# A change to a kernel

A Trainium2 kernel in raw Bass. Each change is traced through the code before it is run; then its result is given, and at the end why.

## The inputs

From the reference program:

~~~python
kernel_name = 'mk_decoder_preln_d1_seqx_r2_efd7c8'
~~~

The reference program's inputs, by name, type and shape:

~~~text
x: float32 [4, 1024, 512]
ctx_1024: float32 [4, 1024, 512]
L0_attn_Wq: float32 [512, 512]
L0_attn_bq: float32 [512]
L0_attn_Wk: float32 [512, 512]
L0_attn_bk: float32 [512]
L0_attn_Wv: float32 [512, 512]
L0_attn_bv: float32 [512]
L0_attn_Wf: float32 [512, 512]
L0_attn_bf: float32 [512]
L0_xattn_Wq_w: float32 [512, 512]
L0_xattn_Wq_b: float32 [512]
L0_xattn_Wk_w: float32 [512, 512]
L0_xattn_Wk_b: float32 [512]
L0_xattn_Wv_w: float32 [512, 512]
L0_xattn_Wv_b: float32 [512]
L0_xattn_Wo_w: float32 [512, 512]
L0_xattn_Wo_b: float32 [512]
L0_xattn_pos_emb: float32 [32, 64]
L0_ffn_ln_g: float32 [512]
L0_ffn_ln_b: float32 [512]
L0_ffn_bn_g: float32 [512]
L0_ffn_bn_b: float32 [512]
L0_ffn_bn_mean: float32 [512]
L0_ffn_bn_var: float32 [512]
L0_ffn_Wr: float32 [512, 8]
L0_ffn_br: float32 [8]
L0_ffn_W_down: float32 [8, 512, 64]
L0_ffn_b_down: float32 [8, 64]
L0_ffn_W_up: float32 [8, 64, 512]
L0_ffn_b_up: float32 [8, 512]
~~~

## The kernel

This version passes the check below. Parts that the changes do not touch are left out, as marked.

~~~python
from contextlib import ExitStack
import concourse.bass as bass
from concourse import mybir
F32 = mybir.dt.float32
U32 = mybir.dt.uint32
ALU = mybir.AluOpType
ACT = mybir.ActivationFunctionType
AX = mybir.AxisListType
B, SEQ, D = 4, 1024, 512
ROWS = B * SEQ
ROW_TILES = ROWS // 128
KT = D // 128
HEADS, DH = 16, 32
A_HEADS = B * HEADS
A_SCALE = 8.0
E, H = 8, 64
N_LOADS = 15
EPS = 1e-5
# ... lines 19 to 25 stand in the diff
def allocators(nc, ctx):
    sems = []
    def sb(name, shape, dt=F32):
        return ctx.enter_context(nc.sbuf_tensor(name, shape, dt))
    def ps(name, shape, dt=F32):
        return ctx.enter_context(nc.psum_tensor(name, shape, dt))
    def sem(name, at_first=0):
        sems.append((ctx.enter_context(nc.semaphore(name)), at_first))
        return sems[-1][0]
# ... lines 35 to 46 left out
def slots(sem, name, at_first=1):
# ... lines 48 to 56 left out
def norm_measure(nc, dve, t, x, j, rows):
# ... lines 58 to 62 left out
    nc.vector.tensor_scalar(t["mv"][x][:, 1:2], t["mv"][x][:, 1:2], EPS, None, ALU.add).then_inc(t["s_var"][x], 1)
# ... lines 64 to 66 left out
def norm_scale(nc, dve, t, x, j, out, rows):
# ... lines 68 to 70 left out
    return nc.vector.tensor_scalar(out, rows, t["mv"][x][:, 0:1], t["rstd"][x][:, 0:1], ALU.subtract, ALU.mult)
def build_memory_projections(nc, ctx_t, wk_t, bk, wv_t, bv, k_heads, v_heads):
    with ExitStack() as ctx:
        sb, ps, sem, sems = allocators(nc, ctx)
        wk, wv = (sb(f"m_w{n}", [128, KT, D]) for n in "kv")
        bk_row, bv_row = (sb(f"m_b{n}", [1, D]) for n in "kv")
        ones = sb("m_ones", [1, 512])
        tokens = sb("m_tokens", [128, KT, SEQ])
        out_sb = [sb(f"m_out{n}", [128, 512]) for n in range(4)]
        acc = [ps(f"m_acc{n}", [128, 512]) for n in range(4)]
        s_w, s_ones, s_tokens, s_used = sem("m_w"), sem("m_ones"), sem("m_tokens"), sem("m_used", 1)
# ... lines 82 to 87 left out
        def _(sp):
            for dst, src in ((wk, wk_t), (wv, wv_t)):
                sp.dma_start(dst[:, :, :], src.rearrange("(k p) n -> p k n", p=128)).then_inc(s_w, 16)
            for dst, src in ((bk_row, bk), (bv_row, bv)):
                sp.dma_start(dst[:, :], src.rearrange("(a n) -> a n", a=1)).then_inc(s_w, 16)
            with sp.Fori(0, B) as b:
                sp.wait_ge(s_used, b + 1)
                sp.dma_start(tokens[:, :, :], ctx_t[bass.ds(b, 1)].rearrange("a (k p) t -> (a p) k t", p=128))\
                    .then_inc(s_tokens, 16)
                for g in range(GROUPS):
                    n = g % 4
                    sp.wait_ge(s_sb[n], 4 * b + g // 4 + 2)
                    if g < 8:
                        f, half = g // 2, g % 2
                        dst = k_heads[bass.ds(b, 1), f * 128:(f + 1) * 128, half * 512:(half + 1) * 512]
                        sp.dma_start(dst.rearrange("a p t -> (a p) t"), out_sb[n][:, :]).then_inc(s_out[n], 16)
                    else:
                        dst = v_heads[bass.ds(b * HEADS, HEADS), :, g - 8, :]
# ... lines 106 to 110 left out
        def _(pe):
            pe.wait_ge(s_w, 64)
            pe.wait_ge(s_ones, 1)
            with pe.Fori(0, B) as b:
                pe.wait_ge(s_tokens, 16 * (b + 1))
                for g in range(GROUPS):
                    n = g % 4
                    pe.wait_ge(s_sb[n], 4 * b + g // 4 + 1)
                    for k in range(KT):
                        if g < 8:
                            f, half = g // 2, g % 2
                            nc.tensor.matmul(acc[n][:, :], wk[:, k, f * 128:(f + 1) * 128],
                                             tokens[:, k, half * 512:(half + 1) * 512], start=(k == 0), stop=False)
# ... lines 124 to 127 left out
                    if g < 8:
                        mm = nc.tensor.matmul(acc[n][:, :], bk_row[:, f * 128:(f + 1) * 128], ones[:, :],
                                              start=False, stop=True)
                    else:
                        mm = nc.tensor.matmul(acc[n][:, :], ones[:, 0:128], bv_row[:, :], start=False, stop=True)
                    mm.then_inc(s_acc[n], 1)
                pe.wait_ge(s_acc[(GROUPS - 1) % 4], 4 * (b + 1))
                pe.sem_inc(s_used, 1)
        def drain(eng, copy, mine):
            with eng.Fori(0, B) as b:
                for g in mine:
                    n = g % 4
                    eng.wait_ge(s_acc[n], 4 * b + g // 4 + 1)
                    eng.wait_ge(s_out[n], 16 * (4 * b + g // 4 + 1))
                    copy(out_sb[n][:, :], acc[n][:, :]).then_inc(s_sb[n], 1)
        @block.vector
        def _(dve):
            nc.vector.memset(ones[:, :], 1.0).then_inc(s_ones, 1)
# ... lines 146 to 152 left out
def row_tile(a, j, x):
    return a[bass.ds((2 * j + x) * 128, 128), :]
def build_self_projections(nc, x_rows, wq, bq, wk, bk, wv, bv, xn_rows, q_heads, k_heads, v_heads, ident_dram):
    with ExitStack() as ctx:
        sb, ps, sem, sems = allocators(nc, ctx)
        w = {n: sb(f"s_w{n}", [128, KT, D]) for n in "qkv"}
        brow = {n: sb(f"s_b{n}", [1, D]) for n in "qkv"}
        ones = sb("s_ones", [1, 128])
        ident = sb("s_ident", [128, 128])
# ... lines 162 to 166 left out
        s_w, s_ones = sem("s_wload"), sem("s_ones")
        s_xn, s_turn, s_xT, s_mm, s_evq, s_evk, s_evv = (
            slots(sem, f"s_s{n}") for n in ("xn", "turn", "xT", "mm", "evq", "evk", "evv"))
        s_x, s_xnout, s_outq, s_outk, s_outv = (dma_slots(sem, f"s_s{n}") for n in ("x", "xnout", "outq", "outk", "outv"))
        norm = norm_buffers(sb, sem, "s_n")
        block = open_block(nc, ctx, sems)
        @block.sync
        def _(sp):
            sp.dma_start(ident[:, :], ident_dram).then_inc(s_w, 16)
            for n, a in (("q", wq), ("k", wk), ("v", wv)):
                sp.dma_start(w[n][:, :, :], a.rearrange("(k p) n -> p k n", p=128)).then_inc(s_w, 16)
            for n, a in (("q", bq), ("k", bk), ("v", bv)):
                sp.dma_start(brow[n][:, :], a.rearrange("(a n) -> a n", a=1)).then_inc(s_w, 16)
            with sp.Fori(0, ROW_TILES // 2) as j:
# ... lines 181 to 186 left out
                for x in range(2):
                    head = 4 * j + 2 * x
# ... lines 189 to 238 left out
        def _(pe):
            pe.wait_ge(s_w, 16 * 7)
            pe.wait_ge(s_ones, 1)
            with pe.Fori(0, ROW_TILES // 2) as j:
                for x in range(2):
                    pe.wait_ge(s_xn[x], j + 2)
                    pe.wait_ge(s_xT[x], j + 1)
                    for k in range(KT):
                        mm = nc.tensor.transpose(turn_ps[x][:, k, :], xn[x][:, k * 128:(k + 1) * 128], ident[:, :])
# ... lines 248 to 272 left out
def build_self_attention(nc, q_heads, k_heads, v_heads, reach, ident_dram):
    with ExitStack() as ctx:
        sb, ps, sem, sems = allocators(nc, ctx)
        ident = sb("a_ident", [128, 128])
        qs = [sb(f"a_q{s}", [DH, 2, QT]) for s in range(2)]
        ks = [sb(f"a_k{s}", [DH, SEQ]) for s in range(2)]
        vs = [sb(f"a_v{s}", [128, 8, DH]) for s in range(2)]
        probs = [sb(f"a_probs{x}", [128, SEQ]) for x in range(2)]
        pt = [sb(f"a_pt{x}", [128, 8, QT]) for x in range(2)]
        rowmax, bias, den, rden = ([sb(f"a_{n}{x}", [128, 1]) for x in range(2)] for n in ("max", "bias", "den", "rden"))
        o_sb = [sb(f"a_o{x}", [128, DH]) for x in range(2)]
        score_ps = [ps(f"a_score{x}", [128, 2, 512]) for x in range(2)]
        pt_ps = ps("a_ptps", [128, 8, QT])
        o_ps = [ps(f"a_ops{x}", [128, 512]) for x in range(2)]
        s_const = sem("a_const")
        s_qk, s_v = slots(sem, "a_qk", 0), slots(sem, "a_vload", 0)
        (s_scored, s_max, s_bias, s_exp, s_turned, s_kept_a, s_kept_d, s_pv, s_rden, s_norm) = (
            sem(f"a_s{n}") for n in ("scored", "max", "bias", "exp", "turned", "kept_a", "kept_d", "pv", "rden", "norm"))
        s_out = dma_slots(sem, "a_out")
        block = open_block(nc, ctx, sems)
        n_pairs = A_HEADS * 4
        last = n_pairs - 1
        def pairs(eng, step):
            step(0, 0)
            with eng.Fori(0, (n_pairs - 2) // 2) as j:
                step(2 * j + 1, 1)
                step(2 * j + 2, 0)
            step(last, 1)
        def early(i, n=1):
            return isinstance(i, int) and i < n
# ... lines 303 to 305 left out
            def load(i, s):
                if not early(i, 2):
                    sp.wait_ge(s_scored, 2 * i - 2)
                head = i // 4
                sp.dma_start(qs[s][:, :, :], q_heads[bass.ds(head, 1), :, bass.ds((i % 4) * 2 * QT, 2 * QT)]
                             .rearrange("a d (x q) -> (a d) x q", x=2)).then_inc(s_qk[s], 16)
                sp.dma_start(ks[s][:, :], k_heads[bass.ds(head, 1)].rearrange("a d t -> (a d) t")).then_inc(s_qk[s], 16)
                if not early(i, 2):
                    sp.wait_ge(s_pv, 2 * i - 2)
                sp.dma_start(vs[s][:, :, :], v_heads[bass.ds(head, 1)].rearrange("a p c d -> (a p) c d")).then_inc(s_v[s], 16)
            pairs(sp, load)
        @block.tensor
        def _(pe):
            pe.wait_ge(s_const, 16)
            def scores(i, s, x):
# ... lines 321 to 325 left out
                for n in range(2):
                    mm = nc.tensor.matmul(score_ps[x][:, n, :], qs[s][:, x, :], ks[s][:, n * 512:(n + 1) * 512],
                                          start=True, stop=True)
                mm.then_inc(s_scored, 1)
            def turn(i, x):
                g = 2 * i + x
                pe.wait_ge(s_exp, g + 1)
                if not early(g):
                    pe.wait_ge(s_kept_a, g)
                    pe.wait_ge(s_kept_d, g)
                for c in range(8):
                    mm = nc.tensor.transpose(pt_ps[:, c, :], probs[x][:, c * 128:(c + 1) * 128], ident[:, :])
                mm.then_inc(s_turned, 1)
            def values(i, s, x):
                g = 2 * i + x
                pe.wait_ge(s_kept_a, g + 1)
                pe.wait_ge(s_kept_d, g + 1)
                if x == 0:
                    pe.wait_ge(s_v[s], 16 * (i // 2 + 1))
                if x or not early(i):
                    pe.wait_ge(s_norm, g if x else g - 1)
                for c in range(8):
                    mm = nc.tensor.matmul(o_ps[x][:, 0:DH], pt[x][:, c, :], vs[s][:, c, :], start=(c == 0), stop=(c == 7))
                mm.then_inc(s_pv, 1)
            def step(i, s):
                first, final = early(i), isinstance(i, int) and i == last
                scores(i, s, 1)
                if not first:
                    values(i - 1, 1 - s, 1)
                turn(i, 0)
                if not final:
                    scores(i + 1, 1 - s, 0)
                values(i, s, 0)
                turn(i, 1)
# ... lines 360 to 363 left out
        def _(dve):
# ... lines 365 to 372 left out
            def keep(i, x):
                g = 2 * i + x
                dve.wait_ge(s_turned, g + 1)
                if not early(i):
                    dve.wait_ge(s_pv, g - 1)
                nc.vector.tensor_copy(pt[x][:, 0:4, :], pt_ps[:, 0:4, :]).then_inc(s_kept_d, 1)
            def norm(i, x):
                g = 2 * i + x
                dve.wait_ge(s_exp, g + 1)
                if x or not early(i):
                    dve.wait_ge(s_norm, g if x else g - 1)
                nc.vector.reciprocal(rden[x][:, :], den[x][:, :]).then_inc(s_rden, 1)
                dve.wait_ge(s_pv, g + 1)
                dve.wait_ge(s_rden, g + 1)
                dve.wait_ge(s_out[x], 32 * i + 16)
                nc.vector.tensor_scalar(o_sb[x][:, :], o_ps[x][:, 0:DH], rden[x][:, 0:1], None, ALU.mult).then_inc(s_norm, 1)
            def step(i, s):
                first, final = early(i), isinstance(i, int) and i == last
                peak(i, 1)
                keep(i, 0)
                if not first:
                    norm(i - 1, 1)
                if not final:
                    peak(i + 1, 0)
                keep(i, 1)
                norm(i, 0)
# ... lines 399 to 402 left out
        def _(act):
            def expo(i, x):
                g = 2 * i + x
                act.wait_ge(s_bias, g + 1)
                if not early(i):
                    act.wait_ge(s_turned, g - 1)
                    act.wait_ge(s_rden, g - 1)
                nc.scalar.activation(probs[x][:, :], score_ps[x][:, :, :].rearrange("p a b -> p (a b)"), ACT.Exp,
                                     bias=bias[x][:, :], scale=A_SCALE, accum_out=den[x][:, :]).then_inc(s_exp, 1)
            def keep(i, x):
                g = 2 * i + x
                act.wait_ge(s_turned, g + 1)
                if not early(i):
                    act.wait_ge(s_pv, g - 1)
                nc.scalar.copy(pt[x][:, 4:8, :], pt_ps[:, 4:8, :]).then_inc(s_kept_a, 1)
            def send(i, x):
                g = 2 * i + x
                act.wait_ge(s_norm, g + 1)
                for half in range(2):
                    act.dma_start(reach(i, x, half), o_sb[x][half * 64:(half + 1) * 64, :]).then_inc(s_out[x], 16)
            def step(i, s):
                first, final = early(i), isinstance(i, int) and i == last
                expo(i, 1)
                keep(i, 0)
                if not first:
                    send(i - 1, 1)
                if not final:
                    expo(i + 1, 0)
                keep(i, 1)
                send(i, 0)
            expo(0, 0)
            pairs(act, step)
            send(last, 1)
            for x in range(2):
                act.wait_ge(s_out[x], 32 * n_pairs + 16)
# ... lines 438 to 440 left out
def build_self_output(nc, ctx_rows, xn_rows, x_rows, wf, bf, wq_t, bq, x1_rows, q_heads, ident_dram):
    with ExitStack() as ctx:
        sb, ps, sem, sems = allocators(nc, ctx)
        w_f, w_q = sb("o_wf", [128, KT, D]), sb("o_wq", [128, KT, D])
        bf_row, bq_row = sb("o_bf", [1, D]), sb("o_bq", [1, D])
        ones, ident = sb("o_ones", [1, 128]), sb("o_ident", [128, 128])
# ... lines 447 to 449 left out
        s_w, s_ones = sem("o_w"), sem("o_ones")
        s_sum, s_cn, s_turn, s_cT, s_f, s_x1, s_x1n, s_turn2, s_x1T, s_q, s_qsb = (
            slots(sem, f"o_s{n}") for n in ("sum", "cn", "turn", "cT", "f", "x1", "x1n", "turn2", "x1T", "q", "qsb"))
# ... lines 453 to 456 left out
        def _(sp):
            sp.dma_start(ident[:, :], ident_dram).then_inc(s_w, 16)
            for dst, a in ((w_f, wf), (w_q, wq_t)):
                sp.dma_start(dst[:, :, :], a.rearrange("(k p) n -> p k n", p=128)).then_inc(s_w, 16)
            for dst, a in ((bf_row, bf), (bq_row, bq)):
                sp.dma_start(dst[:, :], a.rearrange("(a n) -> a n", a=1)).then_inc(s_w, 16)
            with sp.Fori(0, ROW_TILES // 2) as j:
# ... lines 464 to 472 left out
                for x in range(2):
                    sp.wait_ge(s_qsb[x], j + 2)
                    t = 2 * j + x
                    dst = q_heads[bass.ds(t // 8, 1), :, bass.ds((t % 8) * 128, 128)]
# ... lines 477 to 482 left out
        def _(dve):
            nc.vector.memset(ones[:, :], 1.0).then_inc(s_ones, 1)
            with dve.Fori(0, ROW_TILES // 2) as j:
                for x in range(2):
                    dve.wait_ge(s_att[x], 32 * (j + 1) + 16)
                    nc.vector.tensor_tensor(att[x][:, :], att[x][:, :], xn[x][:, :], ALU.add).then_inc(s_sum[x], 1)
# ... lines 489 to 493 left out
                for x in range(2):
# ... lines 495 to 497 left out
                    nc.vector.tensor_tensor(x1[x][:, :], f_ps[x][:, :, :].rearrange("p k n -> p (k n)"), xr[x][:, :], ALU.add)\
# ... lines 499 to 505 left out
        def _(act):
            with act.Fori(0, ROW_TILES // 2) as j:
# ... lines 508 to 524 left out
        def _(pe):
            pe.wait_ge(s_w, 16 * 5)
            pe.wait_ge(s_ones, 1)
            with pe.Fori(0, ROW_TILES // 2) as j:
                for x in range(2):
                    pe.wait_ge(s_cn[x], j + 2)
                    pe.wait_ge(s_cT[x], j + 1)
                    for k in range(KT):
                        mm = nc.tensor.transpose(turn_ps[x][:, k, :], cn[x][:, k * 128:(k + 1) * 128], ident[:, :])
                    mm.then_inc(s_turn[x], 1)
                for x in range(2):
# ... lines 536 to 540 left out
                    nc.tensor.matmul(dst, ones[:, :], bf_row[:, :], start=False, stop=True).then_inc(s_f[x], 1)
                for x in range(2):
                    pe.wait_ge(s_x1n[x], j + 2)
                    pe.wait_ge(s_x1T[x], j + 1)
                    for k in range(KT):
                        mm = nc.tensor.transpose(turn2_ps[x][:, k, :], x1n[x][:, k * 128:(k + 1) * 128], ident[:, :])
                    mm.then_inc(s_turn2[x], 1)
                for x in range(2):
                    pe.wait_ge(s_x1T[x], j + 2)
                    pe.wait_ge(s_qsb[x], j + 1)
                    for o in range(4):
# ... lines 552 to 554 left out
                        mm = nc.tensor.matmul(q_ps[x][:, o, :], bq_row[:, o * 128:(o + 1) * 128], ones[:, :],
                                              start=False, stop=True)
                    mm.then_inc(s_q[x], 1)
# ... lines 558 to 560 left out
def build_cope_attention(nc, n_pairs, q_heads, k_heads, v_heads, pos_emb, reach, ident_dram):
    with ExitStack() as ctx:
        sb, ps, sem, sems = allocators(nc, ctx)
        ident = sb("c_ident", [128, 128])
        emb = sb("c_emb", [D_HEAD, NPOS])
        qs = [sb(f"c_q{s}", [D_HEAD, 2, QT]) for s in range(2)]
        ks = [sb(f"c_k{s}", [D_HEAD, SEQ]) for s in range(2)]
# ... lines 568 to 578 stand in the diff
        negmax = [sb(f"c_neg{x}", [128, 1]) for x in range(2)]
        den = [sb(f"c_den{x}", [128, 1]) for x in range(2)]
        rden = [sb(f"c_rden{x}", [128, 1]) for x in range(2)]
        o_sb = [sb(f"c_o{x}", [128, D_HEAD]) for x in range(2)]
        score_ps = ps("c_score_ps", [128, 2, 512])
        table_ps = ps("c_table_ps", [128, 512])
        o_ps = ps("c_o_ps", [128, 512])
        mask_ps = ps("c_mask_ps", [128, SEQ])
        pt_ps = ps("c_pt_ps", [128, 8, QT])
        s_const = sem("c_const")
        s_qk = slots(sem, "c_qk", 0)
        s_v = slots(sem, "c_v", 0)
        s_scored = sem("c_scored")
        s_tabled = sem("c_tabled")
        s_taken = sem("c_taken")
        s_scan = sem("c_scan")
        s_copy = sem("c_copy")
# ... lines 596 to 601 stand in the diff
        s_z = sem("c_z")
        s_neg = sem("c_neg")
        s_exp = slots(sem, "c_exp")
        s_rden = slots(sem, "c_rden")
        s_turned = sem("c_turned")
        s_ptcopy = sem("c_ptcopy", 1)
        s_pv = sem("c_pv", 1)
        s_norm = slots(sem, "c_norm")
        s_out = dma_slots(sem, "c_out")
        s_pos, s_mask, s_base, s_base1, s_pick1, s_mask2 = (
            slots(sem, f"c_{n}", 0) for n in ("pos", "mask", "base", "base1", "pick1", "mask2"))
        s_pad = sem("c_pad")
# ... lines 614 to 624 stand in the diff
        def bits(mask):
            return mask.bitcast(U32)
        def window(l, x):
            b = LEVELS[l]
            w = win[x][2] if l == NL - 1 else win[x][l % 2]
            return w[:, :].rearrange("p (j e) -> p j e", e=2 * b)
        @block.sync
        def _(sp):
            sp.dma_start(ident[:, :], ident_dram).then_inc(s_const, 16)
            sp.dma_start(emb[:, :], pos_emb).then_inc(s_const, 16)
            def load(i, s, n):
                if not early(i, 2):
                    sp.wait_ge(s_scored, 2 * i - 2)
                head = i // 4
                sp.dma_start(qs[s][:, :, :], q_heads[bass.ds(head, 1), :, bass.ds((i % 4) * 2 * QT, 2 * QT)]
                             .rearrange("a d (x q) -> (a d) x q", x=2)).then_inc(s_qk[s], 16)
                sp.dma_start(ks[s][:, :], k_heads[bass.ds(head, 1)].rearrange("a d t -> (a d) t")).then_inc(s_qk[s], 16)
                if not early(i, 2):
                    sp.wait_ge(s_pv, 2 * i - 1)
                sp.dma_start(vs[s][:, :, :], v_heads[bass.ds(head, 1)].rearrange("a p c d -> (a p) c d")).then_inc(s_v[s], 16)
            load(0, 0, 0)
            with sp.Fori(0, (n_pairs - 2) // 2) as j:
                load(2 * j + 1, 1, j)
                load(2 * j + 2, 0, j + 1)
            load(last, 1, 0)
        @block.tensor
        def _(pe):
            pe.wait_ge(s_const, 32)
            def scores(i, s, x):
                g = 2 * i + x
                if x == 0:
                    pe.wait_ge(s_qk[s], 32 * (i // 2 + 1))
                if not early(g):
                    pe.wait_ge(s_taken, g)
                for n in range(2):
                    mm = nc.tensor.matmul(score_ps[:, n, :], qs[s][:, x, :], ks[s][:, n * 512:(n + 1) * 512],
                                          start=True, stop=True)
                mm = nc.tensor.matmul(table_ps[:, 0:NPOS], qs[s][:, x, :], emb[:, :], start=True, stop=True)
                mm.then_inc(s_scored, 1)
            def turn(i, s, x):
                g = 2 * i + x
# ... lines 666 to 672 stand in the diff
                pe.wait_ge(s_ptcopy, g + 2)
                if x == 0:
                    pe.wait_ge(s_v[s], 16 * (i // 2 + 1))
                if x == 0 and not early(i):
                    pe.wait_ge(s_norm[0], i + 1)
                    pe.wait_ge(s_norm[1], i + 1)
                for c in range(8):
                    mm = nc.tensor.matmul(o_ps[:, x * D_HEAD:(x + 1) * D_HEAD], pt[:, c, :], vs[s][:, c, :],
# ... lines 681 to 710 stand in the diff
                nc.scalar.activation(table[x][:, 0:NPOS], table_ps[:, 0:NPOS], ACT.Copy).then_inc(s_taken, 1)
            def spread(i, l, x):
                at = 2 * NL * i + 2 * l + x
                if l == 0:
                    act.wait_ge(s_taken, 2 * i + x + 1)
# ... lines 716 to 737 stand in the diff
                act.wait_ge(s_turned, g + 1)
                act.wait_ge(s_pv, g + 1)
                nc.scalar.activation(pt[:, :, :], pt_ps[:, :, :], ACT.Copy).then_inc(s_ptcopy, 1)
            def norm(i, x):
                g = 2 * i + x
                act.wait_ge(s_pv, 2 * i + 3)
                act.wait_ge(s_rden[x], i + 2)
                act.wait_ge(s_out[x], 16 * (i + 1))
                nc.scalar.activation(o_sb[x][:, :], o_ps[:, x * D_HEAD:(x + 1) * D_HEAD], ACT.Copy, scale=rden[x][:, :])\
                    .then_inc(s_norm[x], 1)
# ... lines 748 to 778 stand in the diff
        def _(dve):
# ... lines 780 to 807 stand in the diff
                    mask = bits(r1).unsqueeze(2).to_broadcast([128, n, 2 * b])
                    data = table[x][:, b:3 * b].unsqueeze(1).to_broadcast([128, n, 2 * b])
                    dve.sem_inc(s_held, 1)
                    nc.vector.copy_predicated(out, mask, data).then_inc(s_pick, 1)
                    return
# ... lines 813 to 827 stand in the diff
                dve.wait_ge(s_copy, 2 * NL * i + 2 * l + x + 1)
                dve.sem_inc(s_held, 1)
                nc.vector.copy_predicated(
                    o4, bits(mask_ps[:, 0:n]).rearrange("p (j s) -> p j s", s=2).unsqueeze(3).to_broadcast([128, n // 2, 2, 2 * b]),
                    upw[:, :, b:3 * b].unsqueeze(2).to_broadcast([128, n // 2, 2, 2 * b])).then_inc(s_pick1[x], 1)
                dve.wait_ge(s_base1[x], at)
                dve.wait_ge(s_pick1[x], at)
                nc.vector.scalar_tensor_tensor(out=r2, in0=p2[:, :, 1, 0], scalar=float(2 * b), in1=up[:, :],
                                               op0=ALU.subtract, op1=ALU.is_ge).then_inc(s_mask2[x], 1)
                dve.wait_ge(s_mask2[x], at)
                nc.vector.scalar_tensor_tensor(out=h2[:, :, 1], in0=r2, scalar=float(b), in1=h2[:, :, 1],
                                               op0=ALU.mult, op1=ALU.add).then_inc(s_leaf if l == NL - 1 else s_base[x], 1)
                nc.vector.copy_predicated(o4[:, :, 1, :], bits(r2).unsqueeze(2).to_broadcast([128, n // 2, 2 * b]),
                                          upw[:, :, 2 * b:4 * b]).then_inc(s_pick, 1)
            def total(i, s, x):
# ... lines 843 to 851 stand in the diff
            def recip(i, x):
                g = 2 * i + x
                dve.wait_ge(s_exp[x], i + 2)
# ... lines 855 to 897 stand in the diff
        sb, ps, sem, sems = allocators(nc, ctx)
        w_o = sb("r_wo", [128, KT, D])
        bo_row, ones, ident = sb("r_bo", [1, D]), sb("r_ones", [1, 128]), sb("r_ident", [128, 128])
        gain, shift = sb("r_gain", [128, D]), sb("r_shift", [128, D])
        att, aT, x1, x2, y, z, zT = ([sb(f"r_{n}{x}", [128, D]) for x in range(2)] for n in (
# ... lines 903 to 905 left out
        s_w, s_ones = sem("r_w"), sem("r_ones")
        s_turn, s_aT, s_f, s_x2, s_y, s_zn, s_zg, s_z, s_added, s_turn2, s_zT = (
            slots(sem, f"r_s{n}") for n in ("turn", "aT", "f", "x2", "y", "zn", "zg", "z", "added", "turn2", "zT"))
# ... lines 909 to 914 left out
        def _(sp):
            sp.dma_start(ident[:, :], ident_dram).then_inc(s_w, 16)
            sp.dma_start(w_o[:, :, :], wo_t.rearrange("(k p) n -> p k n", p=128)).then_inc(s_w, 16)
            sp.dma_start(bo_row[:, :], bo.rearrange("(a n) -> a n", a=1)).then_inc(s_w, 16)
            for dst, a in ((gain, ln_g), (shift, ln_b)):
                sp.dma_start(dst[:, :], a.rearrange("(a n) -> a n", a=1).to_broadcast([128, D])).then_inc(s_w, 16)
            with sp.Fori(0, B) as b:
                with sp.Fori(0, PER) as jj:
# ... lines 923 to 931 left out
                    for x in range(2):
                        sp.wait_ge(s_zT[x], j + 2)
                        dst = z_t[bass.ds(b, 1), :, bass.ds((2 * jj + x) * 128, 128)]
# ... lines 935 to 937 left out
                sp.dma_start(z_sums[bass.ds(b, 1)].rearrange("a p n -> (a p) n"), zsum[:, :]).then_inc(s_sumout, 16)
# ... lines 939 to 943 left out
        def _(dve):
            nc.vector.memset(ones[:, :], 1.0).then_inc(s_ones, 1)
            dve.wait_ge(s_w, 16 * 5)
            with dve.Fori(0, B) as b:
                dve.wait_ge(s_sumout, 16 * (b + 1))
                nc.vector.memset(zsum[:, :], 0.0).then_inc(s_zero, 1)
                with dve.Fori(0, PER) as jj:
                    j = b * PER + jj
                    for x in range(2):
# ... lines 953 to 955 left out
                        nc.vector.tensor_tensor(x2[x][:, :], f_ps[x][:, :, :].rearrange("p k n -> p (k n)"), x1[x][:, :], ALU.add)\
# ... lines 957 to 963 left out
                    for x in range(2):
                        norm_scale(nc, dve, n2, x, j, y[x][:, :], y[x][:, :]).then_inc(s_zn[x], 1)
                        dve.wait_ge(s_zn[x], j + 2)
                        nc.vector.tensor_tensor(y[x][:, :], y[x][:, :], gain[:, :], ALU.mult).then_inc(s_zg[x], 1)
                        dve.wait_ge(s_zg[x], j + 2)
                        dve.wait_ge(s_turn2[x], j + 1)
                        nc.vector.tensor_tensor(z[x][:, :], y[x][:, :], shift[:, :], ALU.add).then_inc(s_z[x], 1)
                        dve.wait_ge(s_z[x], j + 2)
# ... lines 972 to 976 left out
                        nc.vector.tensor_tensor(zsum[:, :], zsum[:, :], z[x][:, :], ALU.add).then_inc(s_added[x], 1)
        @block.scalar
        def _(act):
            with act.Fori(0, ROW_TILES // 2) as j:
# ... lines 981 to 992 left out
        def _(pe):
            pe.wait_ge(s_w, 16 * 5)
            pe.wait_ge(s_ones, 1)
            with pe.Fori(0, ROW_TILES // 2) as j:
                for x in range(2):
                    pe.wait_ge(s_att[x], 16 * (j + 2))
                    pe.wait_ge(s_aT[x], j + 1)
                    for k in range(KT):
                        mm = nc.tensor.transpose(turn_ps[x][:, k, :], att[x][:, k * 128:(k + 1) * 128], ident[:, :])
                    mm.then_inc(s_turn[x], 1)
                for x in range(2):
# ... lines 1004 to 1008 left out
                    nc.tensor.matmul(dst, ones[:, :], bo_row[:, :], start=False, stop=True).then_inc(s_f[x], 1)
                for x in range(2):
                    pe.wait_ge(s_z[x], j + 2)
                    pe.wait_ge(s_zT[x], j + 1)
                    for k in range(KT):
                        mm = nc.tensor.transpose(turn2_ps[x][:, k, :], z[x][:, k * 128:(k + 1) * 128], ident[:, :])
                    mm.then_inc(s_turn2[x], 1)
# ... lines 1016 to 1018 left out
def build_experts(nc, z_sums, bn_g, bn_b, bn_mean, bn_var, wr, br, w_down, b_down, w_up, b_up, z_t, x2_rows, out_rows, ident_dram):
    with ExitStack() as ctx:
        sb, ps, sem, sems = allocators(nc, ctx)
        ident = sb("e_ident", [128, 128])
        zs = sb("e_zs", [128, B, D])
        ones = sb("e_ones", [128, 128])
# ... lines 1025 to 1029 left out
        logits, mx, negmx, ex, total, pick = (sb(f"e_{n}", [B, m]) for n, m in (
            ("logits", E), ("mx", 1), ("negmx", 1), ("ex", E), ("total", 1), ("pick", 2 * E + 1)))
        order, first = sb("e_order", [B, E]), sb("e_first", [B, 1])
# ... lines 1033 to 1044 left out
        s_in, s_ones, s_mean, s_dve, s_pe, s_act, s_order = (sem(f"e_s{n}") for n in ("in", "ones", "mean", "dve", "pe", "act", "order"))
# ... lines 1046 to 1049 left out
        HALVES = SEQ // 512
        @block.sync
        def _(sp):
            one = lambda a: a.rearrange("(a n) -> a n", a=1)
            with nc.allow_non_contiguous_dma(reason="vectors of 512 as columns"):
                loads = [(ident[:, :], ident_dram), (zs[:, :, :], z_sums.rearrange("b p n -> p b n")),
# ... lines 1056 to 1063 left out
            for b in range(B):
                for n in range(HALVES):
# ... lines 1066 to 1069 left out
                    at = b * SEQ + n * 512
                    sp.dma_start(xr[n][:, :, :], x2_rows[at:at + 512, :].rearrange("(c p) n -> p c n", p=128))\
                        .then_inc(s_xr[n], 16)
                for n in range(HALVES):
                    at = b * SEQ + n * 512
# ... lines 1075 to 1217 left out
    x_rows, out_rows, ident = a["x"].rearrange("b s d -> (b s) d"), a["out"].rearrange("b s d -> (b s) d"), a["ident"]
# ... lines 1219 to 1223 left out
        head = i // 4
# ... lines 1225 to 1264 left out
~~~

## The check

Each version is built for the chip and then run in the instruction-level simulator with its race detector on. The run must end, and the outputs must be finite and agree with the reference within bounds. A version can fail by a data race, a semaphore race, a deadlock, NaN or inf, wrong values, a read of memory that it has not written, or a refusal by the build. The simulator fills memory that was never written with NaN and refuses most reads of bytes that still belong to an earlier tile.

## Change 1, to the kernel above

~~~diff
--- before.py
+++ after.py
@@ -19,7 +19,7 @@
 D_HEAD = DH
 NPOS = 64
 QT = 128
-LEVELS = [32, 16, 8, 4, 2, 1]
+LEVELS = [32, 16, 8, 4, 2]
 NL = len(LEVELS)
 PAD = 96
 SCALE = 1.0 / float(DH) ** 0.5
@@ -568,11 +568,17 @@
         vs = [sb(f"c_v{s}", [128, 8, D_HEAD]) for s in range(2)]
         table = [sb(f"c_table{x}", [128, PAD]) for x in range(2)]
         gate2 = [sb(f"c_gate{x}", [128, SEQ]) for x in range(2)]
-        pos = [sb(f"c_pos{x}", [128, SEQ]) for x in range(2)]
+        pos = [[sb(f"c_pos{s}{x}", [128, SEQ]) for x in range(2)] for s in range(2)]
         logit = [[sb(f"c_logit{s}{x}", [128, SEQ]) for x in range(2)] for s in range(2)]
         win = [[sb(f"c_win{x}{n}", [128, 2 * SEQ]) for n in range(3)] for x in range(2)]
         base = [[sb(f"c_base{x}{l}", [128, SEQ // b]) for l, b in enumerate(LEVELS)] for x in range(2)]
-        interp = [sb(f"c_interp{x}", [128, SEQ]) for x in range(2)]
+        interp = [sb(f"c_interp{x}", [128, SEQ // 2, 2]) for x in range(2)]
+        past1 = [sb(f"c_past1{x}", [128, SEQ // 2, 2]) for x in range(2)]
+        past2 = [sb(f"c_past2{x}", [128, SEQ // 2]) for x in range(2)]
+        slope = [sb(f"c_slope{x}", [128, SEQ // 2, 3]) for x in range(2)]
+        bend = [sb(f"c_bend{x}", [128, SEQ // 2, 2]) for x in range(2)]
+        knot = sb("c_knot", [128, 2])
+        probs = [sb(f"c_probs{x}", [128, SEQ]) for x in range(2)]
         pt = sb("c_pt", [128, 8, QT])
         ones = sb("c_ones", [128, 1])
         rowmax = [sb(f"c_max{x}", [128, 1]) for x in range(2)]
@@ -596,6 +602,8 @@
         s_pick = sem("c_pick")
         s_leaf = sem("c_leaf")
         s_w = sem("c_w")
+        s_past = sem("c_past")
+        s_start = sem("c_start")
         s_pool = sem("c_pool")
         s_read = sem("c_read")
         s_cope = sem("c_cope")
@@ -614,11 +622,13 @@
         s_held = sem("c_held")
         block = open_block(nc, ctx, sems)
         last = n_pairs - 1
-        def pairs(eng, step, before=None, after=None):
+        def pairs(eng, step):
             step(0, 0)
-            with eng.Fori(0, (n_pairs - 2) // 2) as j:
+            step(1, 1)
+            with eng.Fori(1, n_pairs // 2 - 1) as j:
+                step(2 * j, 0)
                 step(2 * j + 1, 1)
-                step(2 * j + 2, 0)
+            step(last - 1, 0)
             step(last, 1)
         def early(i, n=1):
             return isinstance(i, int) and i < n
@@ -666,7 +676,7 @@
                 pe.wait_ge(s_exp[x], i + 2)
                 pe.wait_ge(s_ptcopy, g + 1)
                 for c in range(8):
-                    mm = nc.tensor.transpose(pt_ps[:, c, :], logit[s][x][:, c * 128:(c + 1) * 128], ident[:, :])
+                    mm = nc.tensor.transpose(pt_ps[:, c, :], probs[x][:, c * 128:(c + 1) * 128], ident[:, :])
                 mm.then_inc(s_turned, 1)
             def values(i, s, x):
                 g = 2 * i + x
@@ -681,30 +691,33 @@
                                           start=(c == 0), stop=(c == 7))
                 mm.then_inc(s_pv, 1)
             def step(i, s):
-                first, final = early(i), isinstance(i, int) and i == last
-                for x in range(2):
+                final = isinstance(i, int) and i == last
+                for x in range(2):
+                    if not early(i, 2):
+                        turn(i - 2, s, x)
+                        values(i - 2, s, x)
                     if not final:
                         scores(i + 1, 1 - s, x)
-                    if not first:
-                        turn(i - 1, 1 - s, x)
-                        values(i - 1, 1 - s, x)
             scores(0, 0, 0)
             scores(0, 0, 1)
             pairs(pe, step)
-            for x in range(2):
-                turn(last, 1, x)
-                values(last, 1, x)
+            for i in (last - 1, last):
+                for x in range(2):
+                    turn(i, i % 2, x)
+                    values(i, i % 2, x)
         @block.scalar
         def _(act):
-            def take(i, s, x):
+            def take_gate(i, x):
                 g = 2 * i + x
                 act.wait_ge(s_scored, g + 1)
                 if not early(i):
                     act.wait_ge(s_scan, g - 1)
                 nc.scalar.activation(gate2[x][:, :], score_ps[:, :, :].rearrange("p a b -> p (a b)"), ACT.Tanh, scale=0.5 * SCALE)\
                     .then_inc(s_tabled, 1)
+            def take_logits(i, s, x):
+                g = 2 * i + x
                 if not early(i, 2):
-                    act.wait_ge(s_pv, g - 2)
+                    act.wait_ge(s_z, g - 3)
                 nc.scalar.activation(logit[s][x][:, :], score_ps[:, :, :].rearrange("p a b -> p (a b)"), ACT.Copy, scale=SCALE)
                 if not early(i):
                     act.wait_ge(s_pick, 2 * NL * (i - 1) + x + 1)
@@ -716,22 +729,26 @@
                 if not (early(i) and l == 0):
                     act.wait_ge(s_pick, at - 1)
                 if l == NL - 1 and not early(i):
-                    act.wait_ge(s_cope, 2 * (i - 1) + x + 1)
+                    act.wait_ge(s_start, 2 * (i - 1) + x + 1)
                 b = LEVELS[l]
                 out = window(l, x)
                 if l == 0:
                     if early(i) and x == 0:
-                        act.wait_ge(s_pad, 1)
+                        act.wait_ge(s_pad, 5)
                     src = table[x][:, 0:2 * b].unsqueeze(1).to_broadcast([128, SEQ // b, 2 * b])
                     nc.scalar.activation(out, src, ACT.Copy).then_inc(s_copy, 1)
                 else:
                     src = window(l - 1, x)[:, :, 0:2 * b].unsqueeze(2).to_broadcast([128, SEQ // b // 2, 2, 2 * b])
                     nc.scalar.activation(out.rearrange("p (j s) e -> p j s e", s=2), src, ACT.Copy).then_inc(s_copy, 1)
-            def expo(i, s, x):
+            def past(i, x):
+                act.wait_ge(s_w, 2 * i + x + 1)
+                nc.scalar.activation(past1[x][:, :, :], interp[x][:, :, :], ACT.Relu, bias=knot[:, 0:1])
+                nc.scalar.activation(past2[x][:, :], interp[x][:, :, 1], ACT.Relu, bias=knot[:, 1:2]).then_inc(s_past, 1)
+            def expo(i, x):
                 g = 2 * i + x
                 act.wait_ge(s_neg, g + 1)
                 act.wait_ge(s_rden[x], i + 1)
-                nc.scalar.activation(logit[s][x][:, :], logit[s][x][:, :], ACT.Exp, bias=negmax[x][:, :],
+                nc.scalar.activation(probs[x][:, :], probs[x][:, :], ACT.Exp, bias=negmax[x][:, :],
                                      accum_out=den[x][:, :]).then_inc(s_exp[x], 1)
             def keep(i, x):
                 g = 2 * i + x
@@ -748,31 +765,40 @@
                 act.wait_ge(s_norm[x], i + 2)
                 act.dma_start(reach(i, x), o_sb[x][:, :]).then_inc(s_out[x], 16)
             def step(i, s):
-                first, final = early(i), isinstance(i, int) and i == last
+                final = isinstance(i, int) and i == last
                 for l in range(NL):
                     for x in range(2):
                         spread(i, l, x)
-                    if l == 2 and not first:
+                    if l == 0 and not early(i):
                         for x in range(2):
-                            expo(i - 1, 1 - s, x)
-                    if l in (3, 4):
-                        x = l - 3
-                        if not first:
-                            keep(i - 1, x)
-                        if not final:
-                            take(i + 1, 1 - s, x)
-                if not first:
+                            past(i - 1, x)
+                    if l == 1 and not early(i, 2):
+                        for x in range(2):
+                            expo(i - 2, x)
+                    if l in (2, 3) and not early(i, 2):
+                        keep(i - 2, l - 2)
+                    if l == 2 and not final:
+                        take_gate(i + 1, 0)
+                        take_logits(i + 1, 1 - s, 0)
+                if not early(i, 2):
                     for x in range(2):
-                        norm(i - 1, x)
-            take(0, 0, 0)
-            take(0, 0, 1)
+                        norm(i - 2, x)
+                if not final:
+                    take_gate(i + 1, 1)
+                    take_logits(i + 1, 1 - s, 1)
+            for x in range(2):
+                take_gate(0, x)
+                take_logits(0, 0, x)
             pairs(act, step)
             for x in range(2):
-                expo(last, 1, x)
-            for x in range(2):
-                keep(last, x)
-            for x in range(2):
-                norm(last, x)
+                past(last, x)
+            for i in (last - 1, last):
+                for x in range(2):
+                    expo(i, x)
+                for x in range(2):
+                    keep(i, x)
+                for x in range(2):
+                    norm(i, x)
             for x in range(2):
                 act.wait_ge(s_out[x], 16 * (n_pairs + 1))
         @block.vector
@@ -780,28 +806,30 @@
             nc.vector.memset(ones[:, :], 1.0).then_inc(s_pad, 1)
             for x in range(2):
                 nc.vector.memset(table[x][:, NPOS:PAD], 0.0).then_inc(s_pad, 1)
-            dve.wait_ge(s_pad, 3)
-            def positions(i, x):
+            for n in range(2):
+                nc.vector.memset(knot[:, n:n + 1], -1.0 - n).then_inc(s_pad, 1)
+            dve.wait_ge(s_pad, 5)
+            def positions(i, s, x):
                 g = 2 * i + x
                 dve.wait_ge(s_tabled, g + 1)
-                if not early(i):
-                    dve.wait_ge(s_w, g - 1)
-                nc.vector.tensor_tensor_scan(pos[x][:, :], gate2[x][:, :], ones[:, 0:1].to_broadcast([128, SEQ]), 0.0,
+                if not early(i, 2):
+                    dve.wait_ge(s_w, g - 3)
+                nc.vector.tensor_tensor_scan(pos[s][x][:, :], gate2[x][:, :], ones[:, 0:1].to_broadcast([128, SEQ]), 0.0,
                                              ALU.add, ALU.add).then_inc(s_scan, 1)
                 dve.wait_ge(s_scan, g + 1)
-                nc.vector.tensor_scalar(pos[x][:, :], pos[x][:, :], 0.5, float(NPOS - 1), ALU.mult, ALU.min)\
+                nc.vector.tensor_scalar(pos[s][x][:, :], pos[s][x][:, :], 0.5, float(NPOS - 1), ALU.mult, ALU.min)\
                     .then_inc(s_pos[x], 1)
-            def search(i, l, x):
+            def search(i, s, l, x):
                 b = LEVELS[l]
                 n = SEQ // b
                 here, out = base[x][l], window(l, x)
-                at = 5 * i + l
+                at = (NL - 1) * i + l
                 if not (early(i) and l == 0 and x == 0):
                     dve.wait_ge(s_pick, 2 * NL * i + 2 * l + x)
                 if l == 0:
                     dve.wait_ge(s_pos[x], i + 1)
                     r1 = mask_ps[:, 0:n]
-                    nc.vector.tensor_scalar(r1, pos[x][:, 0:SEQ:b], float(b), None, ALU.is_ge).then_inc(s_mask[x], 1)
+                    nc.vector.tensor_scalar(r1, pos[s][x][:, 0:SEQ:b], float(b), None, ALU.is_ge).then_inc(s_mask[x], 1)
                     dve.wait_ge(s_mask[x], NL * i + 1)
                     nc.vector.tensor_scalar(here[:, :], r1, float(b), None, ALU.mult).then_inc(s_base[x], 1)
                     dve.wait_ge(s_copy, 2 * NL * i + x + 1)
@@ -813,15 +841,15 @@
                 up, upw = base[x][l - 1], window(l - 1, x)
                 upb = up[:, :].unsqueeze(2).to_broadcast([128, n // 2, 2])
                 r1 = mask_ps[:, 0:n].rearrange("p (j s) -> p j s", s=2)
-                r2 = mask_ps[:, 0:n // 2]
-                p2 = pos[x][:, :].rearrange("p (j s b) -> p j s b", s=2, b=b)
+                r2 = mask_ps[:, 512:512 + n // 2]
+                p2 = pos[s][x][:, :].rearrange("p (j s b) -> p j s b", s=2, b=b)
                 h2 = here[:, :].rearrange("p (j s) -> p j s", s=2)
                 o4 = out.rearrange("p (j s) e -> p j s e", s=2)
                 dve.wait_ge(s_base[x], at)
                 nc.vector.scalar_tensor_tensor(out=r1, in0=p2[:, :, :, 0], scalar=float(b), in1=upb,
                                                op0=ALU.subtract, op1=ALU.is_ge).then_inc(s_mask[x], 1)
                 if l == NL - 1 and not early(i):
-                    dve.wait_ge(s_cope, 2 * (i - 1) + x + 1)
+                    dve.wait_ge(s_w, 2 * (i - 1) + x + 1)
                 dve.wait_ge(s_mask[x], NL * i + l + 1)
                 nc.vector.scalar_tensor_tensor(out=h2, in0=r1, scalar=float(b), in1=upb, op0=ALU.mult, op1=ALU.add)\
                     .then_inc(s_base1[x], 1)
@@ -843,9 +871,10 @@
                 g = 2 * i + x
                 dve.wait_ge(s_cope, g + 1)
                 dve.wait_ge(s_taken, g + 1)
-                dve.wait_ge(s_exp[x], i + 1)
+                if not early(i):
+                    dve.wait_ge(s_turned, g - 1)
                 dve.sem_inc(s_held, 1)
-                nc.vector.tensor_tensor_reduce(logit[s][x][:, :], interp[x][:, :], logit[s][x][:, :], 1.0, -3.0e38,
+                nc.vector.tensor_tensor_reduce(probs[x][:, :], interp[x][:, :, :].rearrange("p j s -> p (j s)"), logit[s][x][:, :], 1.0, -3.0e38,
                                                ALU.add, ALU.max, rowmax[x][:, :]).then_inc(s_z, 1)
                 dve.wait_ge(s_z, g + 1)
                 nc.vector.tensor_scalar(negmax[x][:, :], rowmax[x][:, :], -1.0, None, ALU.mult).then_inc(s_neg, 1)
@@ -855,43 +884,67 @@
                 dve.wait_ge(s_norm[x], i + 1)
                 nc.vector.reciprocal(rden[x][:, :], den[x][:, :]).then_inc(s_rden[x], 1)
             def step(i, s):
-                first = early(i)
-                for x in range(2):
-                    positions(i, x)
+                for x in range(2):
+                    positions(i, s, x)
                 for l in range(NL):
                     for x in range(2):
-                        search(i, l, x)
-                    if l == 1 and not first:
+                        search(i, s, l, x)
+                    if l == 2 and not early(i):
+                        total(i - 1, 1 - s, 0)
+                    if l == 3 and not early(i, 2):
                         for x in range(2):
-                            total(i - 1, 1 - s, x)
-                    if l == 4 and not first:
-                        for x in range(2):
-                            recip(i - 1, x)
+                            recip(i - 2, x)
+                if not early(i):
+                    total(i - 1, 1 - s, 1)
             pairs(dve, step)
+            total(last, 1, 0)
             for x in range(2):
-                total(last, 1, x)
+                recip(last - 1, x)
+            total(last, 1, 1)
             for x in range(2):
                 recip(last, x)
         @block.gpsimd
         def _(pool):
-            def leaf(i, s, x):
-                g = 2 * i + x
-                u = base[x][NL - 1]
-                w2 = win[x][2][:, :].rearrange("p (t e) -> p t e", e=2)
+            half = [128, SEQ // 2, 2]
+            def distance(i, s, x):
+                g = 2 * i + x
                 pool.wait_ge(s_leaf, g + 1)
-                nc.gpsimd.tensor_tensor(u[:, :], pos[x][:, :], u[:, :], ALU.subtract).then_inc(s_w, 1)
-                pool.wait_ge(s_pick, 2 * NL * i + 2 * (NL - 1) + x + 1)
                 if not early(i):
                     pool.wait_ge(s_z, g - 1)
-                nc.gpsimd.tensor_tensor(interp[x][:, :], w2[:, :, 1], w2[:, :, 0], ALU.subtract).then_inc(s_pool, 1)
-                pool.wait_ge(s_w, g + 1)
-                pool.wait_ge(s_pool, 2 * g + 1)
-                nc.gpsimd.tensor_tensor(interp[x][:, :], interp[x][:, :], u[:, :], ALU.mult).then_inc(s_pool, 1)
-                pool.wait_ge(s_pool, 2 * g + 2)
-                nc.gpsimd.tensor_tensor(interp[x][:, :], interp[x][:, :], w2[:, :, 0], ALU.add).then_inc(s_cope, 1)
+                nc.gpsimd.tensor_tensor(interp[x][:, :, :], pos[s][x][:, :].rearrange("p (j s) -> p j s", s=2),
+                                        base[x][NL - 1][:, :].unsqueeze(2).to_broadcast(half), ALU.subtract).then_inc(s_w, 1)
+            def bends(i, x):
+                g = 2 * i + x
+                v = window(NL - 1, x)
+                pool.wait_ge(s_pick, 2 * NL * i + 2 * (NL - 1) + x + 1)
+                nc.gpsimd.tensor_tensor(slope[x][:, :, :], v[:, :, 1:4], v[:, :, 0:3], ALU.subtract).then_inc(s_pool, 1)
+                pool.wait_ge(s_pool, 6 * g + 1)
+                nc.gpsimd.tensor_tensor(bend[x][:, :, :], slope[x][:, :, 1:3], slope[x][:, :, 0:2], ALU.subtract)\
+                    .then_inc(s_pool, 1)
+            def weigh(i, x):
+                g = 2 * i + x
+                v = window(NL - 1, x)
+                pool.wait_ge(s_past, g + 1)
+                nc.gpsimd.tensor_tensor(interp[x][:, :, :], interp[x][:, :, :], slope[x][:, :, 0:1].to_broadcast(half), ALU.mult)\
+                    .then_inc(s_pool, 1)
+                pool.wait_ge(s_pool, 6 * g + 3)
+                nc.gpsimd.tensor_tensor(interp[x][:, :, :], interp[x][:, :, :], v[:, :, 0:1].to_broadcast(half), ALU.add)\
+                    .then_inc(s_start, 1)
+                nc.gpsimd.tensor_tensor(past1[x][:, :, :], past1[x][:, :, :], bend[x][:, :, 0:1].to_broadcast(half), ALU.mult)\
+                    .then_inc(s_pool, 1)
+                nc.gpsimd.tensor_tensor(past2[x][:, :], past2[x][:, :], bend[x][:, :, 1], ALU.mult).then_inc(s_pool, 1)
+                pool.wait_ge(s_start, g + 1)
+                pool.wait_ge(s_pool, 6 * g + 5)
+                nc.gpsimd.tensor_tensor(interp[x][:, :, :], interp[x][:, :, :], past1[x][:, :, :], ALU.add).then_inc(s_pool, 1)
+                pool.wait_ge(s_pool, 6 * g + 6)
+                nc.gpsimd.tensor_tensor(interp[x][:, :, 1], interp[x][:, :, 1], past2[x][:, :], ALU.add).then_inc(s_cope, 1)
             def step(i, s):
-                leaf(i, s, 0)
-                leaf(i, s, 1)
+                distance(i, s, 0)
+                bends(i, 0)
+                distance(i, s, 1)
+                weigh(i, 0)
+                bends(i, 1)
+                weigh(i, 1)
             pairs(pool, step)
 def build_cross_output(nc, att_rows, x1_rows, wo_t, bo, ln_g, ln_b, x2_rows, z_t, z_sums, ident_dram):
     with ExitStack() as ctx:
~~~

### Trace

1. Hunks in order.
- `LEVELS` loses its 1, so NL = 5.
- Buffers: `pos` becomes [s][x]; `interp` is reshaped; `past1`, `past2`, `slope`, `bend`, `knot`, `probs` are new; `base` shrinks.
- Semaphores `s_past`, `s_start` are new.
- `pairs` now runs steps 0, 1, a loop, then last-1 and last.
- PE: `turn` reads `probs`; `step(i)` turns pair i-2 and interleaves with `scores(i + 1, ...)`.
- ACT: `take` is split; `past` is new; `expo` works on `probs`; `step` is reordered.
- DVE: `positions` and `search` take s; `r2` moves to mask_ps 512 and up; `total` writes `probs`.
- Pool: `leaf` becomes `distance`, `bends`, `weigh`.
- The SP loads are not changed.

2. Space. The listed tiles come to roughly 165,000 bytes per partition: win 49152, pos and logit 16384 each, slope 12288, and interp, past1, bend, probs, gate2, ks 8192 each are the bulk. The Trainium skill's SBUF page gives about 208 KiB usable, so there is ample room.

3. Does the arithmetic still hold with blocks of two? At b = 2 the window has four entries v0..v3. The first position has d < 2 and the second, one gate later, d < 3. The sum v0 + d·slope0 + relu(d-1)·bend0 + relu(d-2)·bend1 is the piecewise line, and the last term is needed only for s = 1, which `interp[x][:, :, 1]` gives. `knot` is set to -1 and -2 with `-1.0 - n`. At d = 1 from base 62 the padding terms vanish. Values agree.

4. DVE counts. `s_base` gets one at l = 0 and one at each of l = 1..3, so four per pair; `at = (NL - 1) * i + l` asks 4i+1 at l = 1 and 4i+4 at l = 4. `s_base1`, `s_pick1` and `s_mask2` also get four. `s_mask` gets five against `NL * i + l + 1`. `s_pad` gets 1+2+2 = 5. All match.

5. Is `r2` in range? At l = 4, n = 512, so columns 512 to 767 of a 1024-wide tile; at l = 1 they are 512 to 543. It is in the second bank, read once per instruction with an SBUF partner.

6. Pool counts. Order per step is bends(g), weigh(g), then the next g. Slope is 6g+1, bend 6g+2, the first product 6g+3, the two `past` products 6g+4 and 6g+5, the sum 6g+6. The waits 6g+1, 6g+3, 6g+5, 6g+6 each cover what the next instruction reads. All operands are in SBUF, so GpSimd may take them.

7. Reuse of the new buffers. `past(i, x)` overwrites `past1` after `s_w >= 2i+x+1`; that distance waited for `s_z >= g - 1`, hence total(i-1, x), which waited for the `s_cope` of that pair. The old reader is closed. `probs[x]` is rewritten in `total` after `dve.wait_ge(s_turned, g - 1)`, which covers turn(i-1, x). `pos[s][x]` waits `s_w >= g - 3`, the distance of pair i-2. `logit[s][x]` waits `s_z >= g - 3`, total(i-2, x). The last-level window waits `s_start`, after both pool reads of it.

8. Now the loads against the new PE order, since `s_pv` moved one pair later. SP runs `load(i)`: wait `s_scored >= 2 * i - 2`, issue q and k, then `sp.wait_ge(s_pv, 2 * i - 1)`, then issue v, then `load(i+1)`. `s_pv = sem("c_pv", 1)` starts at 1: `keep` for g = 0 waits `s_pv >= 1` before any values. Thus `s_pv >= 2i-1` needs 2i-2 values, the last being values(i-2, 1).

9. First trips by hand.
- load(0) and load(1) have no waits; s_qk[0] = 32, s_qk[1] = 32.
- PE does scores(0,0), scores(0,1), then step(0): scores(1,0) with s_qk[1] >= 32, scores(1,1).
- load(2): `s_scored >= 2` holds, q and k issued, s_qk[0] = 64. Then SP waits `s_pv >= 3`, meaning values(0,0) and values(0,1).
- PE step(1): `early(1, 2)` holds, so no turn; scores(2,0) wants s_qk[0] >= 64 and passes; scores(2,1) passes.
- PE step(2), x = 0: turn(0,0), values(0,0). `s_pv` = 2. Then scores(3, 1, 0) runs `pe.wait_ge(s_qk[s], 32 * (i // 2 + 1))` with i = 3: s_qk[1] >= 64.
- s_qk[1] is still 32, because load(3) stands behind load(2) on SP, and load(2) still waits for `s_pv >= 3`.
- values(0, 1), the only step that raises `s_pv` to 3, is at x = 1 of PE step(2), after scores(3,0).

10. Can something else break this cycle? Only `load` raises `s_qk`, only `values` raises `s_pv`, and both queues take their waits in program order. The printed SP loop is load(1), load(2), load(3), with nothing that lets load(3) overtake. In the old order, step(i) put both scores(i+1) before values(i-1, ...), and load(i) waited only for values(i-2, 1), issued in step(i-1); there the q and k of load(i+1) were free. The delay to i-2 combined with the interleave removes that freedom: scores(i+1, 0) needs load(i+1), which needs values(i-2, 1), which comes after scores(i+1, 0).

11. Does PE reach that point? expo(0) is in ACT step(2) at l = 1, after total(0,0) in DVE step(1) past l = 2 and total(0,1) at its end; past(0, x) in ACT step(1) feeds `weigh`. keep(0,0) at l = 2 of step(2) comes before take_gate(3,0), so values(0,0) completes. ACT then stalls at take_gate(3,0), waiting for `s_scored >= 7`; DVE stalls for want of spreads at l = 3. Everything stops.

12. Weighing. The buffer reuse, counts and arithmetic checked here close, and no race or bad operand was found earlier. The cycle between SP at `s_pv >= 3` and PE at `s_qk[1] >= 64` is independent of timing and is met at pair 2 of the position-encoded attention. The forecast is a deadlock.

Verdict before the run: it deadlocks (chance of passing: 3 in 100).

### Result

The version deadlocked.

~~~text
DeadlockException: Deadlock detected!
simulate(): machine quiescent with 5 timeline(s) still parked — deadlock:
  Core 0: PE waits for SP, SP waits for PE.
  The program has branches, so an instruction said to be still to come may never run.
  Core 0: PE is stuck at I-2325 (RegisterAlu, just before kernel.py:670): c_qk1 (Sem226) is 32 and must be >= 64. SP I-2197 (DMACopy, kernel.py:649) adds 16 on each pass of its loop, and SP is stuck in that loop at I-2233; 3 more instructions would add to it.
  Core 0: SP is stuck at I-2233 (DMACopy, kernel.py:654): c_pv (Sem250) is 2 and must be >= 3. PE I-2314 (Matmult, kernel.py:690) adds 1 on each pass of its loop, and PE is stuck in that loop at I-2325; 11 more instructions would add to it.
  Core 0: DVE is stuck at I-3637 (EventSemaphore, just before kernel.py:858): c_copy (Sem233) is 26 and must be >= 27. ACT I-2712 (Activation, kernel.py:739) adds 1 on each pass of its loop, and ACT is stuck in that loop at I-2773; 39 more instructions would add to it.
  Core 0: ACT is stuck at I-2773 (RegisterAlu, just before kernel.py:715): c_scored (Sem229) is 6 and must be >= 7. PE I-2329 (Matmult, kernel.py:672) would add 1, but comes 3 instructions after I-2325, where PE is stuck; 5 more instructions would add to it.
  Core 0: PL is stuck at I-4365 (RegisterAlu, just before kernel.py:914): c_leaf (Sem235) is 4 and must be >= 5. DVE I-3686 (TensorScalarPtr, kernel.py:866) would add 1, but comes 29 instructions after I-3637, where DVE is stuck; 7 more instructions would add to it.
~~~

## Trying a fix

Steps 8 to 10 found this fault: `c_qk1` is 32 of 64 because SP waits at `c_pv` 2 of 3, before `load(3)`, while PE waits ahead of `values(0, 1)`. The repair must let q and k of pair i+1 go out before the v wait of pair i, keeping that wait.

~~~diff
--- before.py
+++ after.py
@@ -643,5 +643,5 @@
             sp.dma_start(ident[:, :], ident_dram).then_inc(s_const, 16)
             sp.dma_start(emb[:, :], pos_emb).then_inc(s_const, 16)
-            def load(i, s, n):
+            def load_qk(i, s):
                 if not early(i, 2):
                     sp.wait_ge(s_scored, 2 * i - 2)
@@ -650,12 +650,15 @@
                              .rearrange("a d (x q) -> (a d) x q", x=2)).then_inc(s_qk[s], 16)
                 sp.dma_start(ks[s][:, :], k_heads[bass.ds(head, 1)].rearrange("a d t -> (a d) t")).then_inc(s_qk[s], 16)
+            def load_v(i, s):
                 if not early(i, 2):
                     sp.wait_ge(s_pv, 2 * i - 1)
+                head = i // 4
                 sp.dma_start(vs[s][:, :, :], v_heads[bass.ds(head, 1)].rearrange("a p c d -> (a p) c d")).then_inc(s_v[s], 16)
-            load(0, 0, 0)
-            with sp.Fori(0, (n_pairs - 2) // 2) as j:
-                load(2 * j + 1, 1, j)
-                load(2 * j + 2, 0, j + 1)
-            load(last, 1, 0)
+            def step(i, s):
+                load_qk(i, s)
+                if not early(i):
+                    load_v(i - 1, 1 - s)
+            pairs(sp, step)
+            load_v(last, 1)
         @block.tensor
         def _(pe):
~~~

SP now waits only for `values(i - 3, 1)`, in PE `step(i - 1)`, before issuing q and k of pair i+1. Pair i-2's v is out before `values(i - 2, 0)`. Slots, counts and both reuse waits stay, and no buffer is added. `pairs` peels pairs 0 and 1, so no wait goes negative. The ACT, DVE and Pool chains, recounted through the tail, close. What remains is a fault in left-out lines or one that the deadlock hid. Chance of passing: 88 in 100.

The patched version passed the check.

The simulator pass confirms that splitting the load ends the deadlock and that no second fault showed; a chip was not run. The patch cures it: both reuse waits stay, and PE keeps the change's `i - 2` order. "SP now waits only for `values(i - 3, 1)`" omits `sp.wait_ge(s_scored, 2 * i - 2)`, which `load_qk(i + 1, ...)` also takes. "The repair must" is too strong: it names one workable order.

## Why change 1 failed

Each queue takes its waits in program order, as the code and the message show, so a load that is free by its own waits still stands behind an earlier one. The passing kernel has the same `load` lines; there values(i-2, 1) was issued in PE step(i-1), before scores(i+1, 0). A chip would hang too (not run): the Trainium skill's page on debugging hangs lists unsatisfiable semaphore waits as a cause.

The trace in hindsight. The deciding steps 8 to 11 carry the case; c_pv at 2 of 3, c_qk1 at 32 of 64 and ACT's wait for 7 are all in the message.

Two details are false. Step 9: "load(0) and load(1) have no waits". load(1) is called with the loop variable, so `early` is false and it waits s_scored >= 0 and s_pv >= 1; both hold at once, since c_pv starts at 1. Step 10: "step(i) put both scores(i+1) before values(i-1, ...)". The old loop ran scores(i+1, x), turn and values for each x in turn, so values(i-1, 0) came before scores(i+1, 1).

Neither alters the cycle. The failing run settles the deadlock. The patched version passed, so the simulator ran past the cycle and reported no race in the reused buffers of step 7.

To carry over. When a consumer is delayed by one more pair, list the producer queue's waits in order and check that no load needed earlier is queued behind a wait on the delayed consumer's semaphore.
